# A change to a kernel

A Trainium2 kernel in raw Bass. Each change is traced through the code before it is run; then its result is given, and at the end why.

## The inputs

From the reference program:

~~~python
kernel_name = 'mk_flamingo_gated_d4_seqx_r4_90c3b2'
~~~

The reference program's inputs, by name, type and shape:

~~~text
x: float32 [64, 128, 256]
ctx_1024: float32 [64, 128, 256]
mask_BxS2_ff1: float32 [64, 128]
mask_SxS2_if1: int32 [128, 128]
g_xattn: float32 [4]
g_ffn: float32 [4]
L0_xattn_Wq: float32 [256, 256]
L0_xattn_Wk: float32 [256, 256]
L0_xattn_Wv: float32 [256, 256]
L0_xattn_Wo: float32 [256, 256]
L0_xattn_bo: float32 [256]
L0_ffn_ternary_weight: int32 [256, 256]
L0_ffn_bias: float32 [256]
L0_ffn_act_scale: float32 []
L1_xattn_w_q: float32 [256, 256]
L1_xattn_w_k: float32 [256, 16]
L1_xattn_w_v: float32 [256, 16]
L1_xattn_w_o: float32 [256, 256]
L1_ffn_W_fc: float32 [1024, 256]
L1_ffn_b_fc: float32 [1024]
L1_ffn_A_fc: float32 [16, 256]
L1_ffn_B_fc: float32 [1024, 16]
L1_ffn_W_proj: float32 [256, 1024]
L1_ffn_b_proj: float32 [256]
L1_ffn_A_proj: float32 [16, 1024]
L1_ffn_B_proj: float32 [256, 16]
L2_xattn_Wq: float32 [256, 256]
L2_xattn_bq: float32 [256]
L2_xattn_Wk: float32 [256, 256]
L2_xattn_bk: float32 [256]
L2_xattn_Wv: float32 [256, 256]
L2_xattn_bv: float32 [256]
L2_xattn_Wo: float32 [256, 256]
L2_xattn_bo: float32 [256]
L2_xattn_rk_table: float32 [257, 16]
L2_xattn_rv_table: float32 [257, 16]
L2_ffn_base_w: float32 [256, 256]
L2_ffn_base_b: float32 [256]
L2_ffn_gate_w: float32 [10, 256]
L2_ffn_lora_A: float32 [8, 16, 256]
L2_ffn_lora_B: float32 [8, 256, 16]
L3_xattn_Wq: float32 [256, 256]
L3_xattn_bq: float32 [256]
L3_xattn_Wk: float32 [256, 256]
L3_xattn_bk: float32 [256]
L3_xattn_Wv: float32 [256, 256]
L3_xattn_bv: float32 [256]
L3_xattn_Wo: float32 [256, 256]
L3_xattn_bo: float32 [256]
L3_ffn_gate_w: float32 [32, 256]
L3_ffn_gate_b: float32 [32]
L3_ffn_w1: float32 [32, 257, 1024]
L3_ffn_w2: float32 [32, 1025, 256]
~~~

## The kernel

This version passes the check below. Parts that the changes do not touch are left out, as marked.

~~~python
import concourse.bass as bass
from concourse import mybir
from contextlib import ExitStack
import numpy as np
STAGES = 8
def flamingo_program(nc, A, out):
    f32, bf16, i32 = mybir.dt.float32, mybir.dt.bfloat16, mybir.dt.int32
    ALU, ACT, AX = mybir.AluOpType, mybir.ActivationFunctionType, mybir.AxisListType
    RMAX = bass.bass_isa.ReduceOp.max
    NB, P, D = A["x"].shape
    H = 16
    HD = D // H
    VW = 32
# ... lines 14 to 37 left out
    def wait(eng, s, value):
        if not (isinstance(value, int) and value <= 0):
            eng.wait_ge(s, value)
# ... lines 41 to 45 left out
    with ctx:
# ... lines 47 to 64 left out
        later_k = sb("later_k", [P, P])
# ... lines 66 to 84 left out
        v1 = sb("v1", [P, 2, H, VW])
# ... lines 86 to 97 left out
        qd, q2 = [wide[:, i * HD * 8 * H:(i + 1) * HD * 8 * H].rearrange("p (b a h) -> p b a h", b=HD, a=8)
# ... lines 99 to 101 left out
        ps = ctx.enter_context(nc.psum_tensor("ps", [P, 8, SB], f32))
# ... lines 103 to 121 left out
        (xn, xcT, qm, kT, probs, on, oT, nm, nm_hl, e0, rec, mix, headT, ovT, nm_row, qu, qz, mix2, mix3) = scope(
            ("xn", [P, 2, D]), ("xcT", [P, 2, 2 * KT, P]), ("qm", [P, 2, 2, KT, P]), ("kT", [P, 2, KT, P]),
            ("probs", [P, 2, H * P]), ("on", [P, 2, D]), ("oT", [P, 2, KT, P]),
            ("nm", [P, 2, H]), ("nm_hl", [P, 1, 2, H], bf16), ("e0", [P, 2, H]),
            ("rec", [P, 2, H]), ("mix", [P, H, HD + 1]),
            ("headT", [P, 4 * P]), ("ovT", [P, D]), ("nm_row", [2, H * P], bf16), ("qu", [P, 2, KT, P]), ("qz", [P, H, HD]),
# ... lines 128 to 144 left out
        names = """raw_loaded x_loaded const_ready const_step set_tp set_ev set_amax set_red set_dve set_done
            set_pool set_wide set_tanh
            bn_done mv_ready veps_ready rstd_ready xn_ready bias_added x_added
            xT_done xT_ready qk_done v_done q_ready k_ready v_ready s_done max_done nm_ready hi_ready nm_hl_ready
            less_ready ex_ready t_done pT_ready hT_ready h_turned p_ready e0_ready o_done rec_ready mix_ready on_ready oT_done oT_ready
# ... lines 150 to 152 left out
        S = {n: sem(n) for n in names}
# ... lines 154 to 177 left out
        def exists(b):
            return not isinstance(b, int) or 0 <= b < NB
        def ln_stats(dve, st, m, s):
# ... lines 181 to 183 left out
            else:
                dve.wait_ge(S["x_added"], n - NB + 1)
# ... lines 186 to 207 left out
                pool.tensor_tensor(xs(m), xs(m), bias_all[st][:, :], ALU.add).then_inc(S["bias_added"], 1)
# ... lines 209 to 313 left out
        def setup_pool(pool):
# ... lines 315 to 322 left out
            for t, v in ((ones_b, 1.0), (ident, 0.0), (ident_b, 0.0), (causal_q, 0.0), (later_k, 1.0),
# ... lines 324 to 330 left out
            select(later_k[:, :], [[-1, P]], 1, ALU.is_gt, 0.0)
# ... lines 332 to 370 left out
        def setup_dve(dve):
# ... lines 372 to 390 left out
            for k in range(KT):
                for w, src in (("k", raw_k1), ("v", raw_v1)):
                    then(dve.tensor_copy(attn_wT[1, w][:, k, :].rearrange("p (h d) -> p h d", d=HD), bc(src[:, k, :], H, 1)))
            for t in range(KT):
                then(dve.tensor_scalar(bias_qp[:, t, :], parity[:, :], bias_q[3][:, t:t + 1], None, ALU.mult))
            then(dve.tensor_copy(bv_rep[:, :, :, :], bc(bv_col[:, :, :], P, 3)))
            flat = [raw_fc[:, :, :].rearrange("p m n -> p (m n)"), raw_proj[:, :, :].rearrange("p m n -> p (m n)")]
            for i, w in enumerate(flat):
                dve.tensor_reduce(amax[:, i:i + 1], w, AX.X, ALU.max, apply_absolute_value=True).then_inc(S["set_amax"], 1)
            for i, w in enumerate(flat):
                dve.wait_ge(S["set_red"], i + 1)
                scale, inv = amax[:, 4 + i:5 + i], amax[:, 6 + i:7 + i]
                then(dve.tensor_scalar(scale, amax[:, 2 + i:3 + i], 1.0 / QB, None, ALU.mult))
                then(dve.reciprocal(inv, scale))
                then(dve.tensor_scalar(quant[:, :], w, inv, ROUND, ALU.mult, ALU.add))
                then(dve.tensor_scalar(quant[:, :], quant[:, :], -ROUND, QB, ALU.add, ALU.min))
                then(dve.tensor_scalar(quant[:, :], quant[:, :], -QB - 1.0, scale, ALU.max, ALU.mult))
                then(dve.tensor_tensor(quant2[:, :], quant[:, :], w, ALU.subtract))
                then(dve.tensor_tensor(w, quant2[:, :], w, ALU.add))
                (VEC_FC, VEC_PROJ)[i][0] = count[0]
            then(dve.tensor_scalar(act_s[:, 0:1], act_s[:, 0:1], EPS, 3e38, ALU.max, ALU.min))
            then(dve.reciprocal(act_s[:, 1:2], act_s[:, 0:1]))
            dve.wait_ge(S["set_tanh"], 1)
            then(dve.tensor_tensor(act_s[:, 2:3], act_s[:, 0:1], gate(1), ALU.mult))
            for j, (dst, cols, _) in enumerate(adds):
                dve.wait_ge(S["set_tp"], len(jobs) + j + 1)
                dve.tensor_tensor(dst, ps[:, j % 8, 0:cols], dst, ALU.add).then_inc(S["set_wide"], 1)
            dve.wait_ge(S["set_wide"], len(adds))
            for st in HAS_BIAS:
                then(dve.tensor_scalar(bias_all[st][:, :], bias_all[st][:, :], gate(st), None, ALU.mult))
            dve.wait_ge(S["set_ev"], len(jobs))
            dve.memset(v1[:, :, :, HD + 1:VW], 0.0)
            dve.memset(v1[:, :, :, HD:HD + 1], 1.0).then_inc(S["set_done"], 1)
        def head(i):
            g, t, p = i // 4, i // 2 % 2, i % 2
            return g, t, p
        def place(h):
            return h % 8 // 2 * 4 + h // 8 * 2 + h % 2
        def turn_weighed(pe):
            for g in range(4):
                last = pe.transpose(ps[:, 7, g * P:(g + 1) * P], headT[:, g * P:(g + 1) * P], ident[:, :])
            return last
        def attention_sp(sp, a):
            def load(m, s):
                n = NB * a + m
                sp.wait_ge(S["xT_done"], NB * 2 * a + m - 1)
                sp.dma_start(ctx_raw[:, s, :], A["ctx_1024"][m] if isinstance(m, int) else
                             A["ctx_1024"][bass.ds(m, 1)].squeeze(0)).then_inc(ctx_loaded[s], 16)
                if a == 0:
                    wait(sp, S["k_ready"], n - 1)
                    row = A["mask_BxS2_ff1"]
                    sp.dma_start(key_scale[:, s, :], bass.AP(tensor=row.tensor, offset=row.offset + m * P,
                                                             ap=[[0, P], [1, P]])).then_inc(km_loaded[s], 16)
            for m in range(2):
                if a:
                    sp.wait_ge(S["xT_done"], NB * 2 * (a - 1) + NB - 1 + m)
                load_first(sp, a, m)
            with sp.Fori(2, NB - 1, 2) as m:
                load(m, 0)
                load(m + 1, 1)
        def load_first(sp, a, m):
            sp.dma_start(ctx_raw[:, m, :], A["ctx_1024"][m]).then_inc(ctx_loaded[m], 16)
            if a == 0:
                row = A["mask_BxS2_ff1"]
                sp.dma_start(key_scale[:, m, :], bass.AP(tensor=row.tensor, offset=row.offset + m * P,
                                                         ap=[[0, P], [1, P]])).then_inc(km_loaded[m], 16)
        def slot_count(a, m, s):
            return NB // 2 * a * 16 + 16 + 8 * (m - s)
        def attention_pe(pe, a):
            st = 2 * a
            additive = given_q if a == 3 else causal_q
            def N(m):
                return NB * a + m
            def M(m):
                return NB * min(a, 2) + m
            def transpose_in(m, s):
                pe.wait_ge(S["xn_ready"], NB * st + m + 1)
                pe.wait_ge(ctx_loaded[s], slot_count(a, m, s))
                wait(pe, S["x_added"], NB * st + m - 2)
                wait(pe, S["xT_ready"], NB * (st // 2) + m)
                for k in range(KT):
                    pe.transpose(ps[:, 4, k * P:(k + 1) * P], xn[:, s, k * P:(k + 1) * P], ident[:, :])
                for k in range(KT):
# ... lines 474 to 480 stand in the diff
                for o, w in ((0, "q"), (KT, "k")):
                    for t in range(KT):
                        for k in range(KT):
                            last = pe.matmul(ps[:, 5, (o + t) * P:(o + t + 1) * P],
# ... lines 485 to 494 stand in the diff
                last.then_inc(S["v_done"], 1)
            def score(b, s):
                pe.wait_ge(S["q_ready"], M(b) + 1)
                pe.wait_ge(S["k_ready"], N(b) + 1)
                for pair in range(2):
                    wait(pe, S["pT_ready"], 2 * M(b) - 1 + pair)
                    for g in (2 * pair, 2 * pair + 1):
                        pe.matmul(ps[:, g, :], ident_b[:, :], bc(additive[:, :], 4, 1), start=True, stop=True)
                    for j in range(4):
                        for g in (2 * pair, 2 * pair + 1):
                            rows = slice(32 * g, 32 * g + 32)
                            last = pe.matmul(ps[:, g, j * P:(j + 1) * P], qm[rows, s, j % 2, j // 2, :],
                                             kT[rows, s, j // 2, :], start=False, stop=True, skip_group_check=True)
                    last.then_inc(S["s_done"], 1)
            def turn_probs(b, s):
                for half in range(2):
                    pe.wait_ge(S["ex_ready"], 2 * M(b) + half + 1)
                    for i in range(8 * half, 8 * half + 8):
                        last = pe.transpose(ps[:, i // 4, i % 4 * P:(i % 4 + 1) * P], exps[:, i * P:(i + 1) * P],
                                            ident[:, :])
                    last.then_inc(S["t_done"], 1)
            def weigh(b, s):
                pe.wait_ge(S["pT_ready"], 2 * M(b) + 2)
                pe.wait_ge(S["v_ready"], N(b) + 1)
                wait(pe, S["on_ready"], N(b))
                for h in range(H):
# ... lines 521 to 530 stand in the diff
                pe.wait_ge(S["hT_ready"], N(b) + 1)
                turn_weighed(pe).then_inc(S["h_turned"], 1)
            def transpose_out(b, s):
                pe.wait_ge(S["on_ready"], N(b) + 1)
                wait(pe, S["oT_ready"], N(b))
                if exists(b + 2):
                    pe.wait_ge(S["v_ready"], N(b) + 3)
                for k in range(KT):
                    last = pe.transpose(ps[:, 6, D + k * P:D + (k + 1) * P], on[:, s, k * P:(k + 1) * P], ident[:, :])
                last.then_inc(S["oT_done"], 1)
            def project_out(b, s):
                pe.wait_ge(S["oT_ready"], N(b) + 1)
                for k in range(KT):
                    last = pe.matmul(ps[:, 4, 0:D], oT[:, s, k, :], attn_wT[a, "o"][:, k, :], start=(k == 0),
                                     stop=(k == KT - 1))
                last.then_inc(S["y_done"], 1)
            def step(b, s):
                o = 1 - s
                if exists(b):
                    score(b, s)
                if exists(b + 1):
# ... lines 552 to 560 stand in the diff
                    transpose_out(b - 1, o)
                    project_out(b - 1, o)
            over_samples(pe, step)
        def attention_act(act, a):
            st = 2 * a
            def N(m):
                return NB * a + m
            def M(m):
                return NB * min(a, 2) + m
            def exponentiate(b, half):
                act.wait_ge(S["less_ready"], 2 * M(b) + half + 1)
                cols = exps[:, half * 8 * P:(half + 1) * 8 * P]
                act.activation(cols, cols, ACT.Exp, scale=SCALE).then_inc(S["ex_ready"], 1)
            def step(b, s):
                o = 1 - s
                if exists(b + 1):
                    act.wait_ge(S["xT_done"], NB * st + b + 2)
                    wait(act, S["v_done"], N(b))
                    act.copy(xcT[:, o, :, :], ps[:, 4, :].rearrange("p (k n) -> p k n", k=2 * KT))\
                       .then_inc(S["xT_ready"], 1)
                if exists(b - 1):
                    act.wait_ge(S["o_done"], N(b))
                    wait(act, S["h_turned"], N(b) - 1)
                    act.copy(headT[:, :], ps[:, 7, :]).then_inc(S["hT_ready"], 1)
                if exists(b):
                    exponentiate(b, 0)
                    exponentiate(b, 1)
                    if a == 0:
                        wait(act, S["on_ready"], b - 1)
                        act.activation(e0[:, s, :].rearrange("q (t g p) -> q g t p", t=2, g=4),
                                       nm[:, s, :].rearrange("q (g t p) -> q g t p", t=2, g=4), ACT.Exp, scale=-SCALE)\
                           .then_inc(S["e0_ready"], 1)
                if exists(b + 1):
                    act.wait_ge(S["qk_done"], N(b) + 2)
                    wait(act, S["s_done"], 2 * M(b))
                    for p in range(2):
                        if a == 3:
                            for t in range(KT):
                                ins = act.activation(qm[:, o, p, t, :], ps[:, 5, t * P:(t + 1) * P], ACT.Identity,
                                                     bias=bias_qp[:, t, p:p + 1], scale=parity[:, p:p + 1])
                                if p and t:
                                    ins.then_inc(S["q_ready"], 1)
                        else:
                            ins = act.mul(qm[:, o, p, :, :], ps[:, 5, 0:D].rearrange("p (t n) -> p t n", t=KT),
                                          parity[:, p:p + 1])
                            if p:
                                ins.then_inc(S["q_ready"], 1)
                    if a == 3:
                        act.activation(kT[:, o, 0, :], ps[:, 5, D:D + P], ACT.Identity, bias=bias_k[3][:, 0:1])
                        act.activation(kT[:, o, 1, :], ps[:, 5, D + P:D + 2 * P], ACT.Identity,
                                       bias=bias_k[3][:, 1:2]).then_inc(S["k_ready"], 1)
                    elif a == 1:
                        act.copy(kT[:, o, :, :], ps[:, 5, D:2 * D].rearrange("p (t n) -> p t n", t=KT))\
                           .then_inc(S["k_ready"], 1)
                if exists(b):
                    wait(act, S["o_done"], N(b))
                    for half in range(2):
                        act.wait_ge(S["t_done"], 2 * M(b) + half + 1)
                        act.copy(probsT[:, half * 8 * P:(half + 1) * 8 * P],
                                 ps[:, 2 * half:2 * half + 2, :].rearrange("p g n -> p (g n)")).then_inc(S["pT_ready"], 1)
            if a == 0:
                act.wait_ge(S["set_done"], 1)
            over_samples(act, step)
        def attention_dve(dve, a):
            st = 2 * a
            def N(m):
                return NB * a + m
            def M(m):
                return NB * min(a, 2) + m
            def prologue():
                for m in (0, 1):
                    ln_stats(dve, st, m, m)
                    ln_apply(dve, st, m, m, xn[:, m, :])
                ln_stats(dve, st, 2, 0)
            def step(b, s):
                o = 1 - s
                if exists(b):
                    if a == 0:
                        wait(dve, S["e0_ready"], b - 1)
                    for half in range(2):
                        dve.wait_ge(S["s_done"], 2 * M(b) + half + 1)
                        dve.tensor_reduce(nm[:, s, 8 * half:8 * half + 8],
                                          ps[:, 2 * half:2 * half + 2, :].rearrange("p g (j n) -> p (g j) n", n=P), AX.X,
                                          ALU.max).then_inc(S["max_done"], 1)
                    dve.wait_ge(S["max_done"], 2 * M(b) + 2)
                    if a == 0:
                        dve.tensor_scalar(nm[:, s, :], nm[:, s, :], floor[:, :], None, ALU.max).then_inc(S["nm_ready"], 1)
                        dve.wait_ge(S["nm_ready"], b + 1)
                    wait(dve, S["t_done"], 2 * M(b))
                    for half in range(2):
                        dve.tensor_tensor(exps[:, half * 8 * P:(half + 1) * 8 * P].rearrange("p (i n) -> p i n", n=P),
                                          ps[:, 2 * half:2 * half + 2, :].rearrange("p g (j n) -> p (g j) n", n=P),
                                          bc(nm[:, s, 8 * half:8 * half + 8], P, 2), ALU.subtract)\
                           .then_inc(S["less_ready"], 1)
                if exists(b - 1):
                    normalise(b - 1, o)
                if exists(b + 1):
                    dve.wait_ge(S["v_done"], N(b) + 2)
                    wait(dve, S["o_done"], N(b))
                    dve.tensor_copy(v1[:, o, :, 0:HD], ps[:, 6, 0:D].rearrange("p (h d) -> p h d", d=HD))\
                       .then_inc(S["v_ready"], 1)
                    if a == 0:
                        dve.wait_ge(S["q_ready"], M(b) + 2)
                        dve.wait_ge(km_loaded[o], slot_count(0, b + 1, o))
                        wait(dve, S["s_done"], 2 * M(b))
                        dve.tensor_tensor(kT[:, o, :, :], ps[:, 5, D:2 * D].rearrange("p (t n) -> p t n", t=KT),
                                          bc(key_scale[:, o, :], KT, 1), ALU.mult).then_inc(S["k_ready"], 1)
                if exists(b - 1):
                    dve.wait_ge(S["oT_done"], N(b))
                    wait(dve, S["y_done"], N(b) - 2)
                    dve.tensor_copy(oT[:, o, :, :], ps[:, 6, D:2 * D].rearrange("p (k n) -> p k n", k=KT))\
                       .then_inc(S["oT_ready"], 1)
                    dve.wait_ge(S["y_done"], N(b))
                    wait_bias(dve, st, b - 1)
                    dve.scalar_tensor_tensor(xs(b - 1), ps[:, 4, 0:D], gate(st), xs(b - 1), ALU.mult, ALU.add)\
                       .then_inc(S["x_added"], 1)
                if exists(b + 2) and not (isinstance(b, int) and b < 0):
                    ln_apply(dve, st, b + 2, s, xn[:, s, :])
                if exists(b + 3) and not (isinstance(b, int) and b < 0):
                    ln_stats(dve, st, b + 3, o)
            def normalise(b, s):
                dve.wait_ge(S["h_turned"], N(b) + 1)
# ... lines 683 to 689 stand in the diff
                    dve.wait_ge(S["mix_ready"], 2 * b + 2)
                    heads = mix[:, :, :]
                dve.reciprocal(rec[:, s, :], heads[:, :, HD]).then_inc(S["rec_ready"], 1)
                done = N(b) + 1 if a < 3 else 3 * NB + 2 * b + 1
                dve.wait_ge(S["rec_ready"], done)
                if a == 3:
                    dve.tensor_scalar(rec[:, s, :], rec[:, s, :], row_ok[:, :], None, ALU.mult)\
                       .then_inc(S["rec_ready"], 1)
                    dve.wait_ge(S["rec_ready"], done + 1)
                wait(dve, S["oT_done"], N(b) - 1)
                dve.tensor_tensor(on[:, s, :].rearrange("p (h d) -> p h d", d=HD), heads[:, :, 0:HD],
                                  bc(rec[:, s, :], HD, 2), ALU.mult).then_inc(S["on_ready"], 1)
            prologue()
            over_samples(dve, step)
        def N2(m):
            return NB * 2 + m
        def by_head(ap):
            return ap.rearrange("p (h a b) -> p b a h", b=HD, a=8)
        def of_head(ap, h):
            return ap[:, h * P:(h + 1) * P]
        def shifted_sp(sp):
            def load(m, s):
                sp.wait_ge(S["xT_done"], NB * 4 + m - 1)
                sp.dma_start(ctx_raw[:, s, :], A["ctx_1024"][m] if isinstance(m, int) else
                             A["ctx_1024"][bass.ds(m, 1)].squeeze(0)).then_inc(ctx_loaded[s], 16)
            def maxima(b, s):
                sp.wait_ge(S["nm_hl_ready"], b + 1)
                wait(sp, S["oh_done"], b)
                for c in range(2):
                    sp.dma_start(nm_row[c:c + 1, :].rearrange("c (q h) -> c q h", h=H), nm_hl[:, 0, c:c + 1, :])\
                      .then_inc(row_loaded, 16)
            def queries(m, s):
                sp.wait_ge(S["qu_ready"], m + 1)
                sp.dma_start(query_dram[s].rearrange("(t p) n -> p t n", p=P), qu[:, s, :, :]).then_inc(q_stored, 16)
                sp.wait_ge(q_stored, 16 * m + 16)
                wait(sp, S["q2_ready"], m)
                for a in range(8):
                    sp.dma_start(qz[HD * a:HD * (a + 1), :, :],
                                 query_dram[s].rearrange("(h d) (a b) -> a d h b", d=HD, b=HD)[a]).then_inc(z_loaded, 16)
            def step(b, s):
                if exists(b):
                    maxima(b, s)
                if exists(b + 1):
                    queries(b + 1, 1 - s)
                if exists(b + 3) and not (isinstance(b, int) and b < -1):
                    load(b + 3, 1 - s)
            for m in range(2):
                sp.wait_ge(S["xT_done"], NB * 2 + NB - 1 + m)
                load_first(sp, 2, m)
            over_samples(sp, step)
        def shifted_pe(pe):
            a, st = 2, 4
            def transpose_in(m, s):
                pe.wait_ge(S["xn_ready"], NB * st + m + 1)
                pe.wait_ge(ctx_loaded[s], slot_count(a, m, s))
                wait(pe, S["x_added"], NB * st + m - 2)
                for k in range(KT):
                    pe.transpose(ps[:, 4, k * P:(k + 1) * P], xn[:, s, k * P:(k + 1) * P], ident[:, :])
                for k in range(KT):
                    last = pe.transpose(ps[:, 4, (KT + k) * P:(KT + k + 1) * P], ctx_raw[:, s, k * P:(k + 1) * P],
                                        ident[:, :])
                last.then_inc(S["xT_done"], 1)
            def project(m, s):
                pe.wait_ge(S["xT_ready"], NB * (st // 2) + m + 1)
                wait(pe, S["r_read"], 4 * m)
                for o, w in ((0, "q"), (KT, "k")):
                    for t in range(KT):
                        for k in range(KT):
                            last = pe.matmul(ps[:, 5, (o + t) * P:(o + t + 1) * P],
                                             attn_wT[a, w][:, k, t * P:(t + 1) * P], xcT[:, s, o + k, :],
                                             start=(k == 0), stop=(k == KT - 1))
                last.then_inc(S["qk_done"], 1)
                for k in range(KT):
                    last = pe.matmul(ps[:, 6, 0:D], xcT[:, s, KT + k, :], attn_wT[a, "v"][:, k, :],
                                     start=(k == 0), stop=(k == KT - 1))
                last.then_inc(S["v_done"], 1)
            def score_keys(b, s):
                pe.wait_ge(S["qd_ready"], b + 1)
                pe.wait_ge(S["k_ready"], N2(b) + 1)
                wait(pe, S["p_ready"], b)
# ... lines 770 to 782 left out
            def turn_scores(b, part):
                pe.wait_ge(S["sT_ready"], b + 1)
                pe.wait_ge(S["v_ready"], N2(b) + 1)
# ... lines 786 to 798 left out
            def weigh(b, s):
                pe.wait_ge(S["p_ready"], b + 1)
                pe.wait_ge(S["v_ready"], N2(b) + 1)
                wait(pe, S["on_ready"], N2(b))
                for h in range(H):
                    last = pe.matmul(ps[VW * (h % 4):VW * (h % 4 + 1), 7, h // 4 * P:(h // 4 + 1) * P],
                                     v1[:, s, h, :], of_head(probs[:, s, :], h), start=True, stop=True)
                last.then_inc(S["o_done"], 1)
            def weigh_offsets(b, s):
                for c in range(4):
                    if c >= 2:
                        pe.wait_ge(S["ov_masked"], 4 * b + c - 1)
                    elif exists(b + 2):
                        pe.wait_ge(S["qu_ready"], b + 3)
                        pe.wait_ge(S["k_ready"], N2(b) + 3)
                        if c == 1:
                            pe.wait_ge(S["v_ready"], N2(b) + 3)
# ... lines 816 to 821 left out
            def sum_offsets(b, s):
                pe.wait_ge(S["ov_masked"], 4 * b + 4)
                if exists(b + 2):
                    pe.wait_ge(S["xT_ready"], NB * (st // 2) + b + 3)
                wait(pe, S["x_added"], NB * st + b)
                for h in range(H):
# ... lines 828 to 836 left out
            def transpose_out(b, s):
                pe.wait_ge(S["on_ready"], N2(b) + 1)
# ... lines 839 to 841 left out
            def project_out(b, s):
                pe.wait_ge(S["oT_ready"], N2(b) + 1)
# ... lines 844 to 847 left out
            def step(b, s):
# ... lines 849 to 862 left out
                if exists(b + 1):
                    project(b + 1, o)
# ... lines 865 to 878 left out
        def shifted_act(act):
            a, st = 2, 4
            def step(b, s):
                o = 1 - s
                if exists(b):
                    act.wait_ge(S["rel_done"], b + 1)
                    wait(act, S["r_done"], 4 * b)
                    act.copy(by_head(sT[:, :]), ps[:, 0:4, :].rearrange("p g (b a h) -> p (g b) a h", a=8, h=H))\
# ... lines 887 to 891 left out
                if exists(b + 1):
                    act.wait_ge(S["xT_done"], NB * st + b + 2)
                    wait(act, S["v_done"], N2(b))
                    act.copy(xcT[:, o, :, :], ps[:, 4, :].rearrange("p (k n) -> p k n", k=2 * KT))\
                       .then_inc(S["xT_ready"], 1)
# ... lines 897 to 905 left out
                if exists(b):
                    act.wait_ge(S["oh_done"], b + 1)
                    wait(act, S["ov_done"], 4 * b - 4)
                    act.activation(by_head(probs[:, s, :]),
                                   ps[:, 0:4, :].rearrange("p g (b a h) -> p (g b) a h", a=8, h=H), ACT.Exp, scale=SCALE)\
# ... lines 911 to 916 left out
        def expand_queries(pool, m, s):
# ... lines 918 to 925 left out
            for r in range(8):
                ins = pool.tensor_tensor(q2[:, :, r, :], qz[:, :, :].rearrange("p h b -> p b h"),
                                         bc(bc(block8[:, r:r + 1], H, 1).squeeze(2), HD, 1), ALU.mult)
            ins.then_inc(S["q2_ready"], 1)
        def shifted_dve(dve):
            a, st = 2, 4
            def mask_offsets(b):
                for c in range(4):
# ... lines 934 to 936 left out
                    dve.tensor_tensor(by_head(spread_v[:, :])[:, 4 * c:4 * c + 4, :, :],
                                      ps[:, 5 + c % 2, :].rearrange("p (b a h) -> p b a h", a=8, h=H),
                                      bc(bc(block8r[:, :], H, 2), 4, 1), ALU.mult).then_inc(S["ov_masked"], 1)
            def normalise(b, s):
# ... lines 941 to 952 left out
                dve.tensor_tensor(on[:, s, :], mix2[:, :], mix3[:, :], ALU.add).then_inc(S["on_ready"], 1)
            def step(b, s):
# ... lines 955 to 966 left out
                if exists(b + 1):
                    dve.wait_ge(S["v_done"], N2(b) + 2)
                    wait(dve, S["o_done"], N2(b))
                    dve.tensor_copy(v1[:, o, :, 0:HD], ps[:, 6, 0:D].rearrange("p (h d) -> p h d", d=HD))\
                       .then_inc(S["v_ready"], 1)
                if exists(b - 1):
# ... lines 973 to 976 left out
                    dve.tensor_copy(oT[:, o, :, :], ps[:, 6, 0:D].rearrange("p (k n) -> p k n", k=KT))\
                       .then_inc(S["oT_ready"], 1)
                    dve.wait_ge(S["y_done"], N2(b))
                    wait_bias(dve, st, b - 1)
                    dve.scalar_tensor_tensor(xs(b - 1), ps[:, 4, 0:D], gate(st), xs(b - 1), ALU.mult, ALU.add)\
                       .then_inc(S["x_added"], 1)
# ... lines 983 to 1017 left out
        def store_out(sp):
            for m in range(0, NB, 8):
                sp.wait_ge(S["x_added"], NB * (STAGES - 1) + m + 8)
                sp.dma_start(out[m:m + 8].rearrange("b p d -> p b d"), x_all[:, m:m + 8, :]).then_inc(out_stored, 16)
            sp.wait_ge(out_stored, 16 * (NB // 8))
        def plain_pe(pe, st):
# ... lines 1024 to 1034 left out
            def product(b, s):
                pe.wait_ge(S["fxT_ready"], half + b + 1)
                wait(pe, S["x_added"], NB * st + b - 1)
# ... lines 1038 to 1079 left out
        def plain_dve(dve, st):
# ... lines 1081 to 1117 left out
            def add(b, s):
# ... lines 1119 to 1123 left out
                dve.scalar_tensor_tensor(xs(b), ps[:, 4 + s, 0:D], act_s[:, 2:3] if st == 1 else gate(st), xs(b),
                                         ALU.mult, ALU.add).then_inc(S["x_added"], 1)
# ... lines 1126 to 1181 left out
        def wide_pe(pe):
# ... lines 1183 to 1191 left out
            def product(g, s):
                pe.wait_ge(S["hid_ready"], FT * (g + 1))
                for j in range(GROUP):
                    wait(pe, S["x_added"], NB * st + GROUP * g + j - 1)
# ... lines 1196 to 1218 left out
        def wide_dve(dve):
            st = 3
            def step(g, s):
                if group_exists(g + 2) and not (isinstance(g, int) and g < 0):
                    group_norm(dve, st, g + 2, s)
                if group_exists(g):
                    for j in range(GROUP):
# ... lines 1226 to 1228 left out
                        dve.scalar_tensor_tensor(xs(m), ps[:, 6 + j % 2, 0:D], gate(st), xs(m), ALU.mult, ALU.add)\
                           .then_inc(S["x_added"], 1)
# ... lines 1231 to 1317 left out
        def choose_sp(sp):
            sp.wait_ge(S["x_added"], NB * 7)
# ... lines 1320 to 1372 left out
        def experts_pe(pe):
# ... lines 1374 to 1401 left out
            for g in range(NG):
# ... lines 1403 to 1405 left out
                wait(pe, S["x_added"], NB * 7 + GROUP * (g - 1))
# ... lines 1407 to 1418 left out
        def experts_dve(dve):
# ... lines 1420 to 1426 left out
            for g in range(NG):
                dve.wait_ge(S["fin_done"], g + 1)
                i = 4 * (g % 2)
                dve.scalar_tensor_tensor(x_all[:, GROUP * g:GROUP * (g + 1), :], ps[:, i:i + GROUP, 0:D], gate(7),
                                         x_all[:, GROUP * g:GROUP * (g + 1), :], ALU.mult, ALU.add)\
                   .then_inc(S["x_added"], GROUP)
# ... lines 1433 to 1488 left out
~~~

## The check

Each version is built for the chip and then run in the instruction-level simulator with its race detector on. The run must end, and the outputs must be finite and agree with the reference within bounds. A version can fail by a data race, a semaphore race, a deadlock, NaN or inf, wrong values, a read of memory that it has not written, or a refusal by the build. The simulator fills memory that was never written with NaN and refuses most reads of bytes that still belong to an earlier tile.

## Change 1, to the kernel above

~~~diff
--- before.py
+++ after.py
@@ -474,7 +474,7 @@
                     last = pe.transpose(ps[:, 4, (KT + k) * P:(KT + k + 1) * P], ctx_raw[:, s, k * P:(k + 1) * P],
                                         ident[:, :])
                 last.then_inc(S["xT_done"], 1)
-            def project(m, s):
+            def project_qk(m, s):
                 pe.wait_ge(S["xT_ready"], NB * (st // 2) + m + 1)
                 wait(pe, S["q_ready"], M(m))
                 wait(pe, S["k_ready"], N(m))
@@ -485,10 +485,9 @@
                                              attn_wT[a, w][:, k, t * P:(t + 1) * P], xcT[:, s, o + k, :],
                                              start=(k == 0), stop=(k == KT - 1))
                 last.then_inc(S["qk_done"], 1)
+            def project_v(m, s):
                 wait(pe, S["v_ready"], N(m))
                 wait(pe, S["oT_ready"], N(m) - 2)
-                if a == 0:
-                    wait(pe, S["on_ready"], m - 1)
                 for k in range(KT):
                     last = pe.matmul(ps[:, 6, 0:D], xcT[:, s, KT + k, :], attn_wT[a, "v"][:, k, :],
                                      start=(k == 0), stop=(k == KT - 1))
@@ -521,10 +520,10 @@
                     last = pe.matmul(ps[VW * (h % 4):VW * (h % 4 + 1), 7, h // 4 * P:(h // 4 + 1) * P],
                                      v1[:, s, h, :], probsT[:, place(h) * P:(place(h) + 1) * P], start=True, stop=True)
                 if a == 0:
-                    wait(pe, S["oT_ready"], N(b))
-                    if exists(b + 1):
-                        pe.wait_ge(S["v_ready"], N(b) + 2)
-                    last = pe.matmul(ps[:, 6, 0:H * (HD + 1)], later_k[:, :], v1[:, s, :, 0:HD + 1],
+                    wait(pe, S["x_added"], b)
+                    if exists(b + 2):
+                        pe.wait_ge(S["xT_ready"], b + 3)
+                    last = pe.matmul(ps[:, 4, 0:H * (HD + 1)], later_k[:, :], v1[:, s, :, 0:HD + 1],
                                      start=True, stop=True)
                 last.then_inc(S["o_done"], 1)
             def turn_heads(b):
@@ -552,9 +551,12 @@
                     transpose_in(b + 1, o)
                 if exists(b - 1):
                     weigh(b - 1, o)
+                if exists(b + 1):
+                    project_qk(b + 1, o)
+                if exists(b - 1):
                     turn_heads(b - 1)
                 if exists(b + 1):
-                    project(b + 1, o)
+                    project_v(b + 1, o)
                 if exists(b):
                     turn_probs(b, s)
                 if exists(b - 1):
@@ -683,7 +685,7 @@
                 heads = ps[:, 7, :].rearrange("p (h d) -> p h d", d=VW)[:, :, 0:HD + 1]
                 if a == 0:
                     dve.wait_ge(S["e0_ready"], b + 1)
-                    dve.tensor_tensor(mix[:, :, :], ps[:, 6, 0:H * (HD + 1)].rearrange("p (h d) -> p h d", d=HD + 1),
+                    dve.tensor_tensor(mix[:, :, :], ps[:, 4, 0:H * (HD + 1)].rearrange("p (h d) -> p h d", d=HD + 1),
                                       bc(e0[:, s, :], HD + 1, 2), ALU.mult).then_inc(S["mix_ready"], 1)
                     dve.wait_ge(S["mix_ready"], 2 * b + 1)
                     dve.tensor_tensor(mix[:, :, :], heads, mix[:, :, :], ALU.add).then_inc(S["mix_ready"], 1)
~~~

### Trace

1. The diff, in order.
- Hunk 1 renames `project` to `project_qk`. It keeps the waits on `xT_ready`, `q_ready` and `k_ready` and the writes to PSUM bank 5.
- Hunk 2 splits off `project_v` (bank 6, columns 0:D) and drops the a == 0 wait on `on_ready`.
- Hunk 3 moves the `later_k` matmul in `weigh` from bank 6 to bank 4. The waits on `oT_ready` and `v_ready` become waits on `x_added` >= b and, where `exists(b + 2)`, `xT_ready` >= b+3.
- Hunk 4 reorders the TensorE step: `weigh(b-1)`, `project_qk(b+1)`, `turn_heads(b-1)`, `project_v(b+1)`. This applies to a = 0, 1 and 3.
- Hunk 5 makes the VectorE `mix` product read bank 4.

2. Names. `project` was called only in `step` of `attention_pe`, and both new calls there match the new definitions. `shifted_pe` defines its own `project`. `project_qk` and `project_v` use the same `s`, `k` and weights as before, so no name is left dangling.

3. Operand legality. The destination is `ps[:, 4, 0:H * (HD + 1)]`. A bank holds 512 fp32, and 2D columns must fit in it because `ps[:, 5, D:2 * D]` is used; so D <= 256, and 16*(HD+1) = D + 16 <= 272. The stationary and moving operands are unchanged. VectorE reads bank 4 as its single PSUM tensor, with `e0` in SBUF. This is within the Trainium skill's rule (PSUM page) of one PSUM tensor input per VectorE instruction.

4. Bank 4 traffic for a = 0 in step b, in TensorE order: `transpose_in(b+1)` writes it, the `later_k` matmul of sample b-1 writes it, and `project_out(b-1)` writes it. The readers are the ScalarE `xcT` copy of b+1, the VectorE `mix` of b-1, and the VectorE add of b-1.

5. Can the `later_k` matmul overwrite the transposes before ScalarE has copied them? In step b, `weigh(b-1)` waits `xT_ready` >= (b-1)+3 = b+2. ScalarE increments once per sample, so b+2 means samples 0..b+1 have been copied. In step 1 `weigh(0)` waits for 3: samples 0, 1 and 2 were transposed in steps -1, 0 and 1, the last of them just ahead of it. In step 9 the wait is 11, covering sample 10. In step NB-1, `weigh(NB-2)` has `exists(NB)` false and no wait; no transpose was issued in that step either, and the copy of NB-1 was already awaited by `weigh(NB-3)` at count NB. The wait covers every trip.

6. Can it collide with the VectorE add of sample b-2, which reads bank 4? `wait(pe, S["x_added"], b)` called with b-1 needs x_added >= b-1, meaning samples 0..b-2 are added. Stage 0 starts the count at 0, so the number needs no base. Step 1 gives 0 and the wait is skipped, with no earlier project_out in existence. In step NB the wait is NB-1, sample NB-2 added. It closes there.

7. Can `project_out(b-1)` overwrite bank 4 before `mix` is formed? It waits `oT_ready` >= N(b-1)+1 = b. That increment comes from the VectorE oT copy, which waits `oT_done` >= b. The matching `transpose_out(b-1)` waits `on_ready` >= b, and `on` is produced after VectorE has waited on `mix_ready`. The semaphore chain therefore includes completion of the bank 4 read. `transpose_in(b+2)` is later still, behind `x_added` >= b.

8. Does VectorE read the `later_k` result only after it is written? `normalise` waits `h_turned` >= N(b)+1. The turned transposes follow `hT_ready`, for which ScalarE waits `o_done`, attached to `last`, which is the `later_k` matmul when a == 0. PSUM writes land in issue order per the Trainium skill (PSUM page), and the semaphore chain covers it as well. ScalarE is not reading bank 4 at that time: its copy of b+1 is finished by step 5, and its copy of b+2 needs a transpose that waits `x_added` >= b.

9. Accumulation bits: the Trainium skill (PSUM page) states that a first matmul clears the whole bank over the written quadrants. Is any group open in bank 4 then? The transposes accumulate nothing, and `project_out` begins and ends its own group contiguously on the queue, later. The old bank 6 position is now free of this clear. No partial sum is cut.

10. Bank 6 after dropping `on_ready`. That wait protected the old bank 6 product. What remains is v at 0:D and the transposed output at D:2D. `project_v(b+1)` waits `v_ready` >= b+1, so v of sample b is copied out, and `oT_ready` >= b-1, so the output of b-2 is copied out. `transpose_out(b-1)` waits `v_ready` >= b+2 when b+1 exists, so VectorE has left the v columns. In the tail, `transpose_out(NB-3)` has already waited for count NB. Both readers are fenced.

11. Does removing `v_ready` >= N(b)+2 from `weigh` expose `v1`? `weigh(b-1)` still waits `v_ready` >= b, its own sample. VectorE rewrites that slot with b+1 only after `o_done` >= b, which is attached to the last reader of the slot. Covered.

12. Bank 5 with `project_qk` moved earlier. It waits `q_ready` >= M(b)+1 and `k_ready` >= N(b)+1, so both readers of sample b's columns are finished. For a = 0 VectorE waits `q_ready` before reading bank 5, so the two readers do not overlap each other. For a = 1 and 3, both reads are on ScalarE. `xcT` slots are rewritten only after `v_done`, which still follows both projections. Nothing opens here.

13. Bank 7. `project_qk` now sits between `weigh` and `turn_heads`, but touches only bank 5. The `headT` copy still separates the two bank 7 writes through `o_done` and `hT_ready`.

14. Is there a cycle? TensorE in step b at `weigh(b-1)` needs `xT_ready` b+2. ScalarE makes that its first act of step b, needing `xT_done` b+2 (just issued) and `v_done` N(b), from step b-2's `project_v`. To reach step b, ScalarE needs `t_done` of b-1, issued in TensorE step b-1. `x_added` b-1 needs VectorE to finish the add of step b-1, which needs `y_done` from TensorE step b-1. `project_qk` needs `q_ready` and `k_ready` from step b-1. Then `turn_heads` needs `hT_ready`, for which ScalarE needs `o_done` b, already issued. VectorE reaches `normalise(b-1)` after the scores of b, which are issued first, and then waits `v_done` b+2 with `project_v` waiting only on earlier counts. All edges point backwards. The old weigh order had the same direction, and the new one has fewer waits on VectorE.

15. `e0` and `xn`. ScalarE's `e0` write keeps its own `on_ready` wait, so the dropped TensorE wait was not its guard. `xn` slot s is rewritten by `ln_apply(b+2)` after VectorE has waited `v_done` b+2, which follows `transpose_in(b)` on TensorE. Still ordered.

16. Stage edges. The last bank 4 user of stage 0 is still `project_out(NB-1)` with its add, and the first is still `transpose_in(0)`. Handover to the next stage, whose lines are partly left out, sees the same final accesses as before.

17. Weighing: no fault was found. The riskiest new access is the `later_k` write into bank 4 between the ScalarE copy and the output projection. It is closed by `pe.wait_ge(S["xT_ready"], b + 3)` and `wait(pe, S["x_added"], b)` before it, and by the `oT_ready` wait in `project_out` after it. The forecast is that the version passes; the remaining doubt lies in unprinted lines such as the sample loop.

Verdict before the run: it passes the check (chance of passing: 92 in 100).

### Result

The version passed the check.

## Why change 1 passed

A near version failed with a data race:

~~~text
PsumBankConflict: PSUM bank conflict (core 0): PE WRITE(ps) and the earlier DVE READ(ps) both use PSUM bank 4, partitions 0-31, and nothing orders them: the earlier instruction is DVE instruction #1130 and engine PE is only synchronized with DVE instructions through #1129.
[cut]
~~~

From that version to this one:

~~~diff
--- before.py
+++ after.py
@@ -521,5 +521,5 @@
                                      v1[:, s, h, :], probsT[:, place(h) * P:(place(h) + 1) * P], start=True, stop=True)
                 if a == 0:
-                    wait(pe, S["x_added"], b - 1)
+                    wait(pe, S["x_added"], b)
                     if exists(b + 2):
                         pe.wait_ge(S["xT_ready"], b + 3)
~~~

The easiest place to break was the `later_k` matmul, which now writes PSUM bank 4 while VectorE may still be reading the output projection of an earlier sample there (`ps[:, 4, 0:D]` in the add). In step b, `weigh(b - 1)` executes `wait(pe, S["x_added"], b)`, so it needs a count of b-1: samples 0 to b-2 are added. The last earlier VectorE reader of bank 4 is the add of sample b-2, so the bound is exact.

The near version's `b - 1` needs only b-2. While `transpose_in(b + 1)` runs, its own `wait(pe, S["x_added"], NB * st + m - 2)` also gives b-1 and hides the loss. In steps NB-1 and NB no `transpose_in` is issued, and nothing else printed orders the add of b-2 before this write.

The message reports exactly that kind of pair, a PE write after a DVE read on bank 4, with PE synchronized one instruction short. Instruction #1130 is likely that add and #1129 the `oT` copy ahead of it; the message names neither. The rule comes from the message, and the Trainium skill's PSUM page agrees: two engines on one bank and quadrant must be kept apart.

The ScalarE copy is fenced by `pe.wait_ge(S["xT_ready"], b + 3)`, and `project_out` by `oT_ready`.

On a chip. No chip run of this version is shown, and a pass in the simulator leaves that open.

The trace in hindsight. The forecast was right. Step 6 decided it: with b-1 passed in, the wait is b-1, and the add of sample b-2 is finished; the near version's message confirms this is the needed bound. Steps 5 and 7 correctly fence the other two neighbours in bank 4. Step 6 left unsaid that `transpose_in` already carries the same bound except in the last two steps, so the new wait matters only there. Step 16 and the end of step 17 rested on left-out lines, the stage handover and the sample loop; the pass settles both for the simulator.

To carry over. When a matmul moves to a PSUM bank that another engine reads, count its wait against the last reader in the final trips too, where a neighbour's wait that covered it is no longer issued.
